# A change to a kernel

A Trainium2 kernel in raw Bass for eight cores. Each change is traced through the code before it is run; then its result is given, and at the end why.

## The inputs

The reference program's inputs, by name, type and shape, before any split over the cores:

~~~text
L0_attn_x: float32 [8, 2048, 1024]
L0_attn_Wq: float32 [1024, 1024]
L0_attn_Wk: float32 [1024, 1024]
L0_attn_Wv: float32 [1024, 1024]
L0_attn_Wo: float32 [1024, 1024]
L0_ffn_ln_gamma: float32 [1024]
L0_ffn_ln_beta: float32 [1024]
L0_ffn_fc1_q: int32 [1024, 4096]
L0_ffn_fc1_scales: float32 [8, 4096]
L0_ffn_fc1_bias: float32 [4096]
L0_ffn_fc2_q: int32 [4096, 1024]
L0_ffn_fc2_scales: float32 [32, 1024]
L0_ffn_fc2_bias: float32 [1024]
~~~

## The kernel

This version passes the check below. Parts that the changes do not touch are left out, as marked.

~~~python
import numpy as np
from contextlib import ExitStack
import concourse.bass as bass
import concourse.mybir as mybir
from concourse.bass_utils import run_bass_kernel_spmd
F32 = mybir.dt.float32
BF16 = mybir.dt.bfloat16
I32 = mybir.dt.int32
AF = mybir.ActivationFunctionType
ALU = mybir.AluOpType
P = 128
T = 2048
D = 1024
FF = 4096
TB = 512
NTB = 4
NP = 8
NU = 32
NFB = 16
# ... lines 20 to 37 left out
WO_O = 8192
RW_N = 19456
FW_O = [0, 8192]
# ... lines 41 to 54 stand in the diff
    if _p % 2 == 0:
        CHUNKS += [("v", _p // 2, 0), ("v", _p // 2, 1)]
CHUNKS += [("o", _j, 0) for _j in range(8)]
CI = {c: i for i, c in enumerate(CHUNKS)}
NCH = len(CHUNKS)
def cast_slots():
    out = {u: [] for u in range(NU)}
# ... lines 62 to 72 left out
def build_nc():
    nc = bass.Bass("TRN2", target_bir_lowering=False)
    def dram(nm, shape, dt=F32, kind="ExternalInput"):
        return nc.dram_tensor(nm, shape, dt, kind=kind).ap()
    x_in = dram("x_in", [T, D])
    xt = dram("xt", [D, T])
    wq = dram("wq", [NP, P, 1024])
    wk = dram("wk", [NP, P, 1024])
    wv = dram("wv", [4, P, 2048])
    wo = dram("wo", [8, P, 1024])
    fc1q = dram("fc1q", [NFB, P, 2048], I32)
    fc2q = dram("fc2q", [NFB, P, 2048], I32)
    s1 = dram("s1", [NFB, 2048])
    s2 = dram("s2", [NFB, 2048])
    b1 = dram("b1", [P, 32])
    b2 = dram("b2", [P, 8])
    lng = dram("lng", [P, 8])
    lnb = dram("lnb", [P, 8])
    identf = dram("identf", [P, P])
# ... lines 92 to 97 stand in the diff
    sbuf = lambda nm, shape, dt=F32: es.enter_context(nc.sbuf_tensor(nm, shape, dt))
    sem = lambda nm: es.enter_context(nc.semaphore(nm))
    with es:
        RX = sbuf("RX", [P, 16384])
        RH = sbuf("RH", [P, 16384])
        RW = sbuf("RW", [P, RW_N])
        ident = sbuf("ident", [P, P])
# ... lines 105 to 117 left out
        XB = RX[:].bitcast(BF16)
        HB = RH[:].bitcast(BF16)
        WB = RW[:].bitcast(BF16)
        WI = RW[:].bitcast(I32)
        def rh(o, n):
            return RH[:, o:o + n]
        def rw(o, n):
            return RW[:, o:o + n]
        def bank(b, o=0, n=512):
            return PS[:, 512 * b + o:512 * b + o + n]
        def hi_t(R, tb, kt, o=0, n=512):
            a = tb * 8192 + kt * 1024 + o
            return R[:, a:a + n]
        def lo_t(R, tb, kt, o=0, n=512):
            a = tb * 8192 + kt * 1024 + 512 + o
            return R[:, a:a + n]
        def tiles(R, tb, kt, n, lo):
            a = tb * 8192 + kt * 1024
            return R[:, a:a + n * 1024].rearrange("r (k w) -> r k w", k=n)[
                :, :, 512 * lo:512 * lo + 512]
        def split_at(ci):
            kind, i, c = CHUNKS[ci]
            if kind == "q":
                h = 2 * (WQ_O + 1024 * (i % 2))
            elif kind == "k":
                h = 2 * (WK_O + 1024 * (i % 2))
            elif kind == "o":
# ... lines 145 to 149 left out
        def fw_at(dc):
            fb, c = divmod(dc, 4)
            h = 2 * FW_O[fb % 2] + (c // 2) * 4096 + (c % 2) * 1024
            return h, h + 2048
        def ex(e, o=0, n=512):
# ... lines 155 to 167 stand in the diff
        bst = sem("bst")
        lst = sem("lst")
        lse = sem("lse")
        rst = sem("rst")
        st2 = sem("st2")
        hrw = sem("hrw")
# ... lines 174 to 186 stand in the diff
        vd = sem("vd")
        ad = sem("ad")
        ktd = sem("ktd")
# ... lines 190 to 206 left out
        orl = [sem("orl%d" % i) for i in range(NTB)]
# ... lines 208 to 211 left out
        dlo = sem("dlo")
        ymm = sem("ymm")
        yac = sem("yac")
# ... lines 215 to 225 stand in the diff
        fst = [sem("fst%d" % i) for i in range(NEX)]
        LDC = 16 * 6
        LASTN = 4 * (NFB - 1)
        block = es.enter_context(nc.Block())
        @block.sync
# ... lines 231 to 242 stand in the diff
                if dc >= 2:
                    sync.wait_ge(dlo, dc - 1)
                q, sc = (fc1q, s1) if c < 2 else (fc2q, s2)
                sync.dma_start(out=WI[:, DQ_O[s]:DQ_O[s] + 1024],
                               in_=q[fb][:, 1024 * (c % 2):1024 * (c % 2) + 1024]
                               ).then_inc(dql[s], 16)
# ... lines 249 to 266 stand in the diff
                    sync.wait_ge(wlo, ci - 1)
                src = {"q": wq, "k": wk, "v": wv, "o": wo}[kind]
                sync.dma_start(out=rw(SG_O + 1024 * (ci % 2), 1024),
                               in_=src[i][:, 1024 * c:1024 * c + 1024]
                               ).then_inc(wsl[ci % 2], 16)
            load_x_rows(0)
            sync.dma_start(out=ident[:], in_=identf).then_inc(ldc, 16)
            load_dq(0)
            load_dq(1)
            sync.dma_start(out=gs[:], in_=lng).then_inc(ldc, 16)
            sync.dma_start(out=bs[:], in_=lnb).then_inc(ldc, 16)
            sync.dma_start(out=b1s[:], in_=b1).then_inc(ldc, 16)
# ... lines 279 to 308 stand in the diff
                               ).then_inc(exl[e % NEX], 16)
                sync.dma_start(out=ex(e, 512), in_=z_sc[nt, tb]
                               ).then_inc(exl[e % NEX], 16)
            for u in range(NU):
                p, b = divmod(u, 4)
                if u == 0:
                    for ci in SPLIT[1]:
                        load_chunk(ci)
                if 1 <= u < NU - 1:
                    for ci in SPLIT[u + 1]:
                        load_chunk(ci)
                if u == 29:
# ... lines 321 to 330 stand in the diff
                    sync.dma_start(out=o_sc[p, b],
                                   in_=HB[:, 2 * OS_O + 1024 * (u % 2):
                                          2 * OS_O + 1024 * (u % 2) + 1024]
                                   ).then_inc(ost[u % 2], 16)
                if p == 7:
                    sync.wait_ge(kd, 28 + b + 1)
                    sync.wait_ge(ost[b % 2], 16 * ((24 + b) // 2 + 1))
                    sync.dma_start(
                        out=XB[:, b * 8192:b * 8192 + 7 * 1024]
# ... lines 340 to 345 stand in the diff
                sync.dma_start(out=outt[nt * P:nt * P + P, TB * tb:TB * tb + TB], in_=ex(e)
# ... lines 347 to 355 stand in the diff
                sync.wait_ge(fst[i], 16 * len(range(i, 32, NEX)))
        @block.gpsimd
        def _(gpsimd):
            def split_lo(ci):
                h, l = split_at(ci)
                gpsimd.wait_ge(whi, ci + 1)
                gpsimd.tensor_tensor(WB[:, l:l + 1024], rw(SG_O + 1024 * (ci % 2), 1024),
                                     WB[:, h:h + 1024], ALU.subtract).then_inc(wlo, 1)
# ... lines 364 to 394 stand in the diff
                for k in range(2):
                    gpsimd.dma_start(
                        out=st_sc[k].rearrange("(i r) -> r i", r=P),
# ... lines 398 to 430 stand in the diff
                vector.tensor_tensor(t, y, y, ALU.mult)
                vector.drain()
                vector.tensor_tensor(t, t, a, ALU.mult)
                vector.drain()
                vector.tensor_scalar(t, t, -0.5, 1.5, ALU.mult, ALU.add)
                vector.drain()
                vector.tensor_tensor(out, t, y, ALU.mult)
                vector.drain()
# ... lines 439 to 446 stand in the diff
                    vector.bn_aggr(MV[:, 2 * i:2 * i + 2], BN[:])
                    vector.drain()
                mv = MV[:, 8 * b:8 * b + 8].rearrange("r (i k) -> r i k", k=2)
                a = AV[:, 8 * b:8 * b + 8]
                vector.tensor_scalar_add(a[:, 0:4].unsqueeze(2), mv[:, :, 1:2], EPS_LN)
                vector.drain()
                vector.scalar_tensor_tensor(a[:, 4:8].unsqueeze(2), a[:, 0:4].unsqueeze(2),
                                            EPS_LN, mv[:, :, 1:2], ALU.mult, ALU.add)
                vector.tensor_copy(SR[:, 4 * b:4 * b + 4].unsqueeze(2), mv[:, :, 0:1])
                vector.drain()
                vector.engine_nop().then_inc(lst, 1)
                vector.wait_ge(lse, b + 1)
                newton(LT[:, 0:8], a, LT[:, 16:24], NW[:, 8 * b:8 * b + 8])
                vector.tensor_copy(SR[:, 16 + 4 * b:20 + 4 * b], NW[:, 8 * b:8 * b + 4])
                vector.drain()
# ... lines 462 to 478 stand in the diff
                vector.scalar_tensor_tensor(
                    rw(DQ_O[s], 1024), WI[:, DQ_O[s]:DQ_O[s] + 1024], -128.0,
                    rw(DQ_O[s] + 1024, 1024), ALU.add, ALU.mult).then_inc(dsc, 1)
            def y_lo(n):
                for ft in range(2):
# ... lines 484 to 486 left out
                    vector.tensor_tensor(WB[:, yb + 512:yb + 1024],
                                         rw(YT_O + 512 * (yi % 2), 512),
                                         WB[:, yb:yb + 512], ALU.subtract).then_inc(ylo, 1)
            def z_add(n, nt):
                zi = 8 * n + nt
                z = rh(4096 * (n % 4) + 512 * nt, 512)
                vector.wait_ge(zd, zi + 1)
                if n < 4:
                    vector.tensor_scalar(z, bank(zbank(zi)), 1.0, b2s[:, nt:nt + 1],
                                         ALU.mult, ALU.add).then_inc(zev, 1)
# ... lines 497 to 513 stand in the diff
                vector.tensor_scalar_min(rh(TQ_O, 512), bank(0), CLIP).then_inc(qmn, 1)
            def max_q(u):
                vector.wait_ge(qln, u + 1)
                if u >= 2:
                    vector.wait_ge(cd, 2 * (u - 2) + 2)
                vector.scalar_tensor_tensor(
                    rh(QB_O + 512 * (u % 2), 512), rh(TQ_O, 512), EPS_PHI, bank(0),
                    ALU.add, ALU.max).then_inc(qev, 1)
            def min_k(u):
                vector.wait_ge(kd, u + 1)
                vector.tensor_scalar_min(rh(TK_O, 512), bank(1), CLIP).then_inc(kmn, 1)
            def max_k(u):
# ... lines 526 to 528 left out
                vector.scalar_tensor_tensor(
                    rh(KB_O + 512 * (u % 2), 512), rh(TK_O, 512), EPS_PHI, bank(1),
                    ALU.add, ALU.max).then_inc(kev, 1)
            def masks(u):
                if u >= 1:
                    vector.wait_ge(cd, 2 * u)
                for i in range(2):
                    vector.wait_ge(ad, 2 * u + i + 1)
                    vector.tensor_tensor(rh(AM_O + 512 * i, 512), bank(3 + i), mask[:],
                                         ALU.mult).then_inc(aev, 1)
            def states(u):
                b = u % 4
                for c in range(4):
# ... lines 542 to 547 left out
                    for h in range(2):
# ... lines 549 to 553 left out
                        else:
                            vector.tensor_tensor(new, RH[r0:r1, st(j - 1):st(j - 1) + 65],
                                                 src, ALU.add)
                    vector.drain()
                vector.engine_nop().then_inc(sev, 1)
            def divide(u):
                if u >= 1:
                    vector.wait_ge(dd, u)
                for i in range(2):
                    vector.wait_ge(cd, 2 * u + i + 1)
                    g = bank(6 + i, 0, 260).rearrange("r (g e) -> r g e", e=65)
                    vector.tensor_scalar_add(DN[:, 4 * i:4 * i + 4].unsqueeze(2),
                                             g[:, :, 64:65], EPS_DEN)
                vector.drain()
                vector.reciprocal(DN[:, 8:16], DN[:, 0:8])
                vector.drain()
                for i in range(2):
                    g = bank(6 + i, 0, 260).rearrange("r (g e) -> r g e", e=65)
                    inst = vector.tensor_tensor(
                        rh(NM_O, 512).rearrange("r (g e) -> r g e", e=128)[
                            :, :, 64 * i:64 * i + 64],
                        g[:, :, 0:64],
                        DN[:, 8 + 4 * i:12 + 4 * i].unsqueeze(2).broadcast_to([P, 4, 64]),
                        ALU.mult)
                    if i == 1:
                        inst.then_inc(nev, 1)
            def o_parts(u):
                p, b = divmod(u, 4)
                if p == 7:
                    return hi_t(XB, b, 7), lo_t(XB, b, 7)
                o = 2 * OS_O + 1024 * (u % 2)
                return HB[:, o:o + 512], HB[:, o + 512:o + 1024]
            def o_lo(u):
# ... lines 587 to 614 stand in the diff
                if n == 0:
                    dequant(2)
# ... lines 617 to 644 stand in the diff
                vector.wait_ge(zsp[tb], 16)
            vector.memset(rh(V_O, 4160).rearrange("r (g e) -> r g e", e=65)[:, :, 64:65], 1.0)
            vector.drain()
# ... lines 648 to 651 left out
            for u in range(NU):
                nu = u + 1
                masks(u)
                if nu < NU:
                    min_q(nu)
                states(u)
                if nu < NU:
                    max_q(nu)
                divide(u)
                if nu < NU:
# ... lines 662 to 676 stand in the diff
                kind, i, c = CHUNKS[ci]
                h, _ = split_at(ci)
                if kind == "q" and i >= 2:
                    scalar.wait_ge(qd, 4 * (i - 1))
                if kind == "k" and i >= 2:
# ... lines 682 to 689 stand in the diff
                    scalar.wait_ge(dlo, 4 * NFB)
                scalar.wait_ge(wsl[ci % 2], 16 * (ci // 2 + 1))
                scalar.copy(WB[:, h:h + 1024], rw(SG_O + 1024 * (ci % 2), 1024)
                            ).then_inc(whi, 1)
            def root(b):
                scalar.wait_ge(lst, b + 1)
                scalar.activation(LT[:, 8:16], AV[:, 8 * b:8 * b + 8], AF.Ln)
                scalar.drain()
                scalar.activation(LT[:, 0:8], LT[:, 8:16], AF.Exp, scale=-0.5
                                  ).then_inc(lse, 1)
            def h_hi(b, kt):
                scalar.wait_ge(gbd, 8 * b + kt + 1)
                scalar.copy(hi_t(XB, b, kt), rh(HT_O + 512 * kt, 512)).then_inc(nhi, 1)
            def dq_hi(dc):
# ... lines 704 to 711 stand in the diff
                    scalar.wait_ge(zd, 32 * (fb - 1))
                scalar.copy(WB[:, h:h + 1024], rw(DQ_O[dc % 2], 1024)).then_inc(dhi, 1)
            def y_act(n):
                fb = n // 4
                for ft in range(2):
                    yi = 2 * n + ft
                    yb = 2 * (Y_O + 1024 * (n % 2) + 512 * ft)
                    scalar.wait_ge(ymm, yi + 1)
                    if yi >= 2:
                        scalar.wait_ge(ylo, yi - 1)
                    scalar.activation(rw(YT_O + 512 * (yi % 2), 512), bank(yi % 2),
                                      AF.Silu, bias=b1s[:, 2 * fb + ft:2 * fb + ft + 1])
                    if n >= 2 and ft == 0:
                        scalar.wait_ge(zd, 8 * (n - 1))
                    scalar.activation(WB[:, yb:yb + 512], bank(yi % 2),
# ... lines 727 to 737 stand in the diff
                                 in_=rh(4096 * tb, 4096).rearrange("r (n t) -> r n t", n=8)
                                 ).then_inc(zsp[tb], 16)
            def soft(done, tmp, at, u, landed):
                scalar.wait_ge(done, u + 1)
                scalar.activation(rh(at, 512), rh(at, 512), AF.Exp)
                scalar.drain()
                scalar.activation(rh(at, 512), rh(at, 512), AF.Ln, bias=1.0
                                  ).then_inc(landed, 1)
            def v_out(v, tt):
                g, b = divmod(v, 4)
                scalar.wait_ge(vd, 4 * v + tt + 1)
                if g >= 1:
                    scalar.wait_ge(cd, 2 * (8 * (g - 1) + 4 + b + 1))
                scalar.copy(rh(v_at(b, tt), 260).rearrange("r (h e) -> r h e", e=65)[:, :, 0:64],
                            bank(2, 0, 256).rearrange("r (h e) -> r h e", e=64)
                            ).then_inc(vev, 1)
            def k_rows(u):
# ... lines 755 to 757 left out
                scalar.copy(rh(KN_O, 512), bank(5)).then_inc(kne, 1)
            def o_hi(u):
                p, b = divmod(u, 4)
                scalar.wait_ge(dd, u + 1)
                if p == 7:
                    h = hi_t(XB, b, 7)
                else:
                    if u >= 2:
                        scalar.wait_ge(ost[u % 2], 16 * (u // 2))
                    o = 2 * OS_O + 1024 * (u % 2)
# ... lines 768 to 783 stand in the diff
                if n == 0:
                    dq_hi(2)
                y_act(n)
                if n < 3:
                    for kt in range(8):
                        h_hi(n + 1, kt)
                if n == 0:
                    dq_hi(3)
                if n == 2:
                    dq_hi(4)
                if n == 3:
                    for dc in (5, 6, 7):
# ... lines 796 to 810 stand in the diff
            for tb in range(2):
                scalar.wait_ge(zsp[tb], 16)
            for tt in range(4):
                v_out(0, tt)
            for u in range(NU):
                nu = u + 1
                nv = nu < NU and (nu // 4) % 2 == 0
# ... lines 818 to 823 left out
                if nu < NU:
# ... lines 825 to 827 left out
                for ci in SPLIT[u]:
                    split_hi(ci)
                if nv:
                    v_out(v, 3)
                if nu < NU:
                    soft(kmn, 0, TK_O, nu, kln)
                if u == NU - 1:
# ... lines 835 to 840 left out
        def _(tensor):
# ... lines 842 to 844 left out
                return tensor.matmul(out, ll, rh_, start=False, stop=stop)
            def proj_q(u, half):
# ... lines 847 to 853 stand in the diff
                        tensor.wait_ge(yac, 8 * NFB)
                w = 2 * (WQ_O + 1024 * (p % 2))
                for kt in range(4 * half, 4 * half + 4):
                    inst = mm3(bank(0), WB[:, w + 128 * kt:w + 128 * kt + 128],
                               WB[:, w + 1024 + 128 * kt:w + 1024 + 128 * kt + 128],
                               hi_t(XB, b, kt), lo_t(XB, b, kt),
                               start=(kt == 0), stop=(kt == 7))
                if half == 1:
                    inst.then_inc(qd, 1)
            def proj_k(u, half):
# ... lines 864 to 870 stand in the diff
                for kt in range(4 * half, 4 * half + 4):
                    inst = mm3(bank(1), WB[:, w + 128 * kt:w + 128 * kt + 128],
                               WB[:, w + 1024 + 128 * kt:w + 1024 + 128 * kt + 128],
                               hi_t(XB, b, kt), lo_t(XB, b, kt),
                               start=(kt == 0), stop=(kt == 7))
                if half == 1:
                    inst.then_inc(kd, 1)
# ... lines 878 to 884 stand in the diff
                for kt in range(8):
                    inst = mm3(bank(2, 0, 256), hi_t(XB, b, kt, 128 * tt, 128),
                               lo_t(XB, b, kt, 128 * tt, 128),
                               WB[:, w + 256 * kt:w + 256 * kt + 256],
                               WB[:, w + 2048 + 256 * kt:w + 2048 + 256 * kt + 256],
                               start=(kt == 0), stop=(kt == 7))
                inst.then_inc(vd, 1)
            def scores(u):
# ... lines 893 to 898 left out
                for c in range(4):
                    for h in range(2):
                        r0, r1 = 64 * h, 64 * h + 64
                        inst = tensor.matmul(
                            bank(3 + h, 128 * c, 128), RH[r0:r1, k + 128 * c:k + 128 * c + 128],
# ... lines 904 to 908 left out
                for c in range(4):
                    inst = tensor.transpose(bank(5, 128 * c, 128), rh(k + 128 * c, 128), ident[:])
                inst.then_inc(ktd, 1)
            def state_steps(u):
                p, b = divmod(u, 4)
# ... lines 914 to 918 left out
                for c in range(4):
                    if not (b == 3 and c == 3):
                        inst = tensor.matmul(
                            bank(6 + c // 2, 130 * (c % 2), 130), rh(KN_O + 128 * c, 128),
                            rh(v_at(b, c) + 130 * (p % 2), 130), start=True, stop=True)
# ... lines 924 to 927 left out
            def outputs(u):
                p, b = divmod(u, 4)
# ... lines 930 to 932 left out
                for c in range(4):
                    first = b == 0 and c == 0
                    for h in range(2):
                        inst = tensor.matmul(
                            bank(6 + h, 65 * c, 65), rh(AM_O + 512 * h + 128 * c, 128),
                            rh(v_at(b, c) + 130 * (p % 2) + 65 * h, 65),
                            start=True, stop=first)
                    for h in range(2):
                        r0, r1 = 64 * h, 64 * h + 64
                        if not first:
                            inst = tensor.matmul(
                                bank(6 + h, 65 * c, 65),
# ... lines 945 to 949 left out
            def turn(u):
                tensor.wait_ge(nev, u + 1)
                for c in range(4):
                    inst = tensor.transpose(bank(5, 128 * c, 128), rh(NM_O + 128 * c, 128),
                                            ident[:])
                inst.then_inc(dd, 1)
            def wo_mm(i, half):
                tb, jt = divmod(i, 8)
                if half == 0:
                    tensor.wait_ge(wlo, CI["o", jt, 0] + 1)
                    tensor.wait_ge(orl[tb], 16)
                    tensor.wait_ge(olo, 28 + tb + 1)
                    if i < 2:
                        tensor.wait_ge([qev, kev][i], NU)
                    else:
                        tensor.wait_ge(gmu, i - 1)
                w = 2 * (WO_O + 1024 * jt)
                for kt in range(4 * half, 4 * half + 4):
                    inst = mm3(bank(i % 2), WB[:, w + 128 * kt:w + 128 * kt + 128],
                               WB[:, w + 1024 + 128 * kt:w + 1024 + 128 * kt + 128],
                               hi_t(XB, tb, kt), lo_t(XB, tb, kt),
# ... lines 971 to 973 left out
            def turn_x(b):
                tensor.wait_ge(hrw, 4 * b + 4)
                for kt in range(8):
                    if 8 * b + kt >= 2:
                        tensor.wait_ge(gbd, 8 * b + kt - 1)
# ... lines 979 to 985 stand in the diff
                w = 2 * FW_O[fb % 2]
                for ft in range(2):
                    yi = 2 * n + ft
                    if yi >= 2:
                        tensor.wait_ge(yac, yi - 1)
                    if tb == 0:
# ... lines 992 to 998 stand in the diff
                                   hi_t(XB, tb, kt), lo_t(XB, tb, kt),
                                   start=(kt == 0), stop=(kt == 7))
                    inst.then_inc(ymm, 1)
            def z_mm(m):
                fb, tb = divmod(m, 4)
                w = 2 * FW_O[fb % 2] + 4096
                for nt in range(8):
                    zi = 8 * m + nt
                    if nt == 0:
                        tensor.wait_ge(dlo, 4 * fb + 4)
# ... lines 1009 to 1015 left out
                    for ft in range(2):
                        a = w + 1024 * ft + 128 * nt
                        yb = 2 * (Y_O + 1024 * (m % 2) + 512 * ft)
                        inst = mm3(bank(zbank(zi)), WB[:, a:a + 128],
                                   WB[:, a + 2048:a + 2048 + 128],
                                   WB[:, yb:yb + 512], WB[:, yb + 512:yb + 1024],
                                   start=(ft == 0), stop=(ft == 1))
                    inst.then_inc(zd, 1)
            tensor.wait_ge(ldc, LDC)
            turn_x(0)
            for n in range(4 * NFB + 1):
                if n < 4 * NFB:
# ... lines 1028 to 1038 left out
            tensor.wait_ge(zev, 32 * NFB)
            for tt in range(4):
                proj_v(0, tt)
            for u in range(NU):
                nu = u + 1
                nv = nu < NU and (nu // 4) % 2 == 0
                v = 4 * (nu // 8) + nu % 4
                if nu < NU:
# ... lines 1047 to 1054 left out
                if nu < NU:
# ... lines 1056 to 1059 left out
                if nu < NU:
# ... lines 1061 to 1068 left out
                if nu < NU:
# ... lines 1070 to 1082 left out
def kernel(L0_attn_x, L0_attn_Wq, L0_attn_Wk, L0_attn_Wv, L0_attn_Wo,
# ... lines 1084 to 1091 left out
    common = {
        "wq": by_rows(L0_attn_Wq, P), "wk": by_rows(L0_attn_Wk, P),
        "wv": by_rows(L0_attn_Wv, 256), "wo": by_rows(L0_attn_Wo, P),
        "fc1q": np.ascontiguousarray(
            i32(L0_ffn_fc1_q).reshape(8, P, NFB, 256).transpose(2, 1, 0, 3).reshape(NFB, P, 2048)),
        "fc2q": np.ascontiguousarray(
            i32(L0_ffn_fc2_q).reshape(NFB, 2, P, D).transpose(0, 2, 1, 3).reshape(NFB, P, 2048)),
        "s1": np.ascontiguousarray(
            f32(L0_ffn_fc1_scales).reshape(8, NFB, 256).transpose(1, 0, 2).reshape(NFB, 2048)),
        "s2": f32(L0_ffn_fc2_scales).reshape(NFB, 2048),
# ... lines 1102 to 1111 left out
    in_maps = [dict(common, x_in=x[b], xt=np.ascontiguousarray(x[b].T))
# ... lines 1113 to 1115 left out
~~~

## The check

Each version is built for the chip and then run in the instruction-level simulator with its race detector on. The run must end, and the outputs must be finite and agree with the reference within bounds. A version can fail by a data race, a semaphore race, a deadlock, NaN or inf, wrong values, a read of memory that it has not written, or a refusal by the build. The simulator fills memory that was never written with NaN and refuses most reads of bytes that still belong to an earlier tile. The race detector takes semaphore waits and drains, with what follows from them, as order. Queue order serves between TensorE's matmuls and transposes, except in the row-tile case below; on another engine it does not order a compute instruction's write after an earlier compute instruction's read, whatever the distance. It also counts as data races, when nothing orders them, two engines on one PSUM bank and 32-partition quadrant, reads included; two matmuls from different row tiles of one tiling mode into one bank and quadrant; and two Pool instructions in which different Q7 cores both read or both write the same 16 partitions, the cores being counted from each operand's start partition. A wait on an engine's compute instruction covers its earlier compute instructions. Most reads of SBUF or PSUM bytes last written under another tensor's name are refused, padding included.

## Change 1, to the kernel above

~~~diff
--- before.py
+++ after.py
@@ -41,14 +41,14 @@
 Y_O = 12288
 YT_O = 14336
 DQ_O = [16384, 4096]
-RT_O = [[6144, 7168, 15360, 18432], [8192, 9216, 10240, 11264]]
+RT_O = [6144, 7168, 15360, 18432]
 HT_O = 12288
-XC_O = [16384, 17408, 15360]
-NXC = 3
-MR_O = [18432, 3072]
-MW_O = [16384, 17408]
-G_O = 6144
-NEX = 6
+XC_O = 6144
+XD_O = 7168
+XR_O = 15360
+XN0 = 8
+XSTEP = 3
+NEX = 10
 CHUNKS = [("q", 0, 0), ("k", 0, 0), ("v", 0, 0), ("v", 0, 1)]
 for _p in range(1, NP):
     CHUNKS += [("q", _p, 0), ("k", _p, 0)]
@@ -92,6 +92,7 @@
     maskw = dram("maskw", [P, 512], BF16)
     outt = dram("outt", [D, T], kind="ExternalOutput")
     st_sc = dram("st_sc", [2, T], kind="Internal")
+    xn_sc = dram("xn_sc", [NTB, 4, P, 2048], BF16, kind="Internal")
     o_sc = dram("o_sc", [NP, NTB, P, 1024], BF16, kind="Internal")
     z_sc = dram("z_sc", [8, NTB, P, TB], kind="Internal")
     es = ExitStack()
@@ -155,13 +156,17 @@
             i = e % NEX
             if i < 4:
                 return rh(12288 + 1024 * i + o, n)
-            return rw(4096 + 1024 * (i - 4) + o, n)
+            return rw([4096, 5120, 6144, 7168, 0, 2048][i - 4] + o, n)
+        def rt(b, tt):
+            if b == 1:
+                return rw(RT_O[tt], 1024)
+            return rh([0, None, 4096, 8192][b] + 1024 * tt, 1024)
         def st(j):
             return ST_O + 65 * (j % 8)
         def v_at(b, tt):
             return V_O + (4 * b + tt) * 260
         ldc = sem("ldc")
-        xnl = [sem("xnl%d" % i) for i in range(8)]
+        xnl = [sem("xnl%d" % i) for i in range(16)]
         wsl = [sem("wsl%d" % i) for i in range(2)]
         whi = sem("whi")
         wlo = sem("wlo")
@@ -174,13 +179,16 @@
         thd = sem("thd")
         gbd = sem("gbd")
         nhi = sem("nhi")
-        nfr = sem("nfr")
-        mrl = [sem("mrl%d" % i) for i in range(2)]
-        xcl = [sem("xcl%d" % i) for i in range(NXC)]
+        nfr = [sem("nfr%d" % i) for i in range(2)]
+        xcl = sem("xcl")
+        xrl = sem("xrl")
         rsb = sem("rsb")
         rmu = sem("rmu")
+        rzi = sem("rzi")
         rhi = sem("rhi")
         rlo = sem("rlo")
+        xst = sem("xst")
+        xrd = [sem("xrd%d" % i) for i in range(NTB)]
         zsp = [sem("zsp%d" % i) for i in range(NTB)]
         qd = sem("qd")
         kd = sem("kd")
@@ -215,11 +223,7 @@
         ylo = sem("ylo")
         zd = sem("zd")
         zev = sem("zev")
-        mwl = [sem("mwl%d" % i) for i in range(2)]
         exl = [sem("exl%d" % i) for i in range(NEX)]
-        esb = sem("esb")
-        emu = sem("emu")
-        epr = sem("epr")
         gsi = sem("gsi")
         gmu = sem("gmu")
         oev = sem("oev")
@@ -231,12 +235,9 @@
         def _(sync):
             def load_x_rows(b):
                 for tt in range(4):
-                    if b >= 2:
-                        sync.wait_ge(thd, [8, 24][b - 2])
                     r = 4 * b + tt
-                    sync.dma_start(out=rw(RT_O[b == 1][tt], 1024),
-                                   in_=x_in[r * P:(r + 1) * P, :]
-                                   ).then_inc(xnl[4 * (b == 1) + tt], 16)
+                    sync.dma_start(out=rt(b, tt), in_=x_in[r * P:(r + 1) * P, :]
+                                   ).then_inc(xnl[r], 16)
             def load_dq(dc):
                 fb, c = divmod(dc, 4)
                 s = dc % 2
@@ -249,18 +250,28 @@
                 sync.dma_start(out=rw(DQ_O[s] + 1024, 1024),
                                in_=sc[fb:fb + 1, 1024 * (c % 2):1024 * (c % 2) + 1024]
                                .partition_broadcast(P)).then_inc(dql[s], 16)
-            def load_stats(at, landed, tb):
-                for k in range(2):
-                    sync.dma_start(
-                        out=rw(at[tb % 2] + 512 * k, 512),
-                        in_=st_sc[k:k + 1, TB * tb:TB * tb + TB].partition_broadcast(P)
-                    ).then_inc(landed[tb % 2], 16)
             def load_xc(m):
                 tb, q4 = divmod(m, 4)
+                if m == 0:
+                    sync.wait_ge(st2, 32)
+                    sync.wait_ge(thd, 32)
+                else:
+                    sync.wait_ge(rlo, m)
+                if q4 == 0:
+                    for k in range(2):
+                        sync.dma_start(
+                            out=rw([XR_O, 18432][k], 512),
+                            in_=st_sc[k:k + 1, TB * tb:TB * tb + TB].partition_broadcast(P)
+                        ).then_inc(xrl, 16)
                 sync.dma_start(
-                    out=rw(XC_O[m % NXC], 1024).rearrange("r (k t) -> r k t", k=2),
+                    out=rw(XC_O, 1024).rearrange("r (k t) -> r k t", k=2),
                     in_=xt[256 * q4:256 * q4 + 256, TB * tb:TB * tb + TB]
-                    .rearrange("(k r) t -> r k t", r=P)).then_inc(xcl[m % NXC], 16)
+                    .rearrange("(k r) t -> r k t", r=P)).then_inc(xcl, 16)
+            def keep_xc(m):
+                tb, q4 = divmod(m, 4)
+                sync.wait_ge(rlo, m + 1)
+                sync.dma_start(out=xn_sc[tb, q4], in_=WB[:, 2 * XD_O:2 * XD_O + 2048]
+                               ).then_inc(xst, 16)
             def load_chunk(ci):
                 kind, i, c = CHUNKS[ci]
                 if ci >= 2:
@@ -279,30 +290,27 @@
             sync.dma_start(out=b2s[:], in_=b2).then_inc(ldc, 16)
             sync.dma_start(out=mask[:], in_=maskw).then_inc(ldc, 16)
             load_x_rows(1)
-            load_dq(2)
-            load_dq(3)
             load_x_rows(2)
             load_x_rows(3)
-            for dc in range(4, 4 * NFB):
+            for dc in range(2, 4 * NFB):
                 load_dq(dc)
-            sync.wait_ge(dlo, 4 * NFB)
-            sync.wait_ge(st2, 32)
-            sync.wait_ge(thd, 32)
-            load_stats(MR_O, mrl, 0)
-            for m in range(NXC):
-                load_xc(m)
+                m, r = divmod(dc - 6 - XN0 + 3, XSTEP)
+                if r == 0 and 0 <= m <= 16:
+                    if m >= 1:
+                        keep_xc(m - 1)
+                    if m < 16:
+                        load_xc(m)
+            sync.wait_ge(rlo, 16)
             load_chunk(0)
             load_chunk(1)
-            sync.wait_ge(zd, 8 * LASTN)
-            load_stats(MR_O, mrl, 1)
-            for m in range(NXC, 16):
-                if m in (6, 10):
-                    sync.wait_ge(rmu, 4 * (m - 6) // 4 + 4)
-                    load_stats(MR_O, mrl, (m - 6) // 4 + 2)
-                sync.wait_ge(rlo, m - NXC + 1)
-                load_xc(m)
-                if m in (8, 9):
-                    load_chunk(m - 6)
+            sync.wait_ge(xst, 16 * 16)
+            for tb in range(NTB):
+                sync.wait_ge(ymm, 2 * (LASTN + tb + 1))
+                sync.dma_start(
+                    out=XB[:, 8192 * tb:8192 * tb + 8192].rearrange("r (q w) -> r q w", q=4),
+                    in_=xn_sc[tb].rearrange("q r w -> r q w")).then_inc(xrd[tb], 16)
+                if tb in (1, 2):
+                    load_chunk(tb + 1)
             def load_ex(e):
                 tb, nt = divmod(e, 8)
                 sync.dma_start(out=ex(e), in_=xt[nt * P:nt * P + P, TB * tb:TB * tb + TB]
@@ -321,10 +329,7 @@
                     for tb in range(NTB):
                         sync.wait_ge(zsp[tb], 16)
                     sync.wait_ge(vd, 64)
-                    sync.wait_ge(rlo, 16)
-                    load_stats(MW_O, mwl, 0)
-                    load_stats(MW_O, mwl, 1)
-                    for e in range(NEX):
+                    for e in range(6):
                         load_ex(e)
                 if u < 28:
                     sync.wait_ge(olo, u + 1)
@@ -340,6 +345,10 @@
                         .rearrange("r (p w) -> r p w", p=7),
                         in_=o_sc[0:7, b].rearrange("p r w -> r p w")
                     ).then_inc(orl[b], 16)
+            sync.wait_ge(kd, NU)
+            sync.wait_ge(wlo, NCH)
+            for e in range(6, NEX):
+                load_ex(e)
             for e in range(32):
                 tb, nt = divmod(e, 8)
                 sync.wait_ge(oev, e + 1)
@@ -347,9 +356,6 @@
                                ).then_inc(fst[e % NEX], 16)
                 f = e + NEX - 2
                 if e >= 2 and f < 32:
-                    if f % 8 == 0 and f >= 16:
-                        sync.wait_ge(emu, f - 8)
-                        load_stats(MW_O, mwl, f // 8)
                     sync.wait_ge(fst[f % NEX], 16 * (f // NEX))
                     load_ex(f)
             for i in range(NEX):
@@ -364,31 +370,29 @@
             def h_lo(b, kt):
                 gpsimd.wait_ge(nhi, 8 * b + kt + 1)
                 gpsimd.tensor_tensor(lo_t(XB, b, kt), rh(HT_O + 512 * kt, 512),
-                                     hi_t(XB, b, kt), ALU.subtract).then_inc(nfr, 1)
+                                     hi_t(XB, b, kt), ALU.subtract).then_inc(nfr[0], 1)
             def dq_lo(dc):
                 h, l = fw_at(dc)
                 gpsimd.wait_ge(dhi, dc + 1)
                 gpsimd.tensor_tensor(WB[:, l:l + 1024], rw(DQ_O[dc % 2], 1024),
                                      WB[:, h:h + 1024], ALU.subtract).then_inc(dlo, 1)
             def x_sub(m):
-                tb = m // 4
-                gpsimd.wait_ge(xcl[m % NXC], 16 * (m // NXC + 1))
-                gpsimd.wait_ge(mrl[tb % 2], 32 * (tb // 2 + 1))
-                t = rw(XC_O[m % NXC], 1024).rearrange("r (k t) -> r k t", k=2)
-                a = rw(MR_O[tb % 2], 512).unsqueeze(1).broadcast_to([P, 2, TB])
+                gpsimd.wait_ge(xcl, 16 * (m + 1))
+                gpsimd.wait_ge(xrl, 32 * (m // 4 + 1))
+                t = rw(XC_O, 1024).rearrange("r (k t) -> r k t", k=2)
+                a = rw(XR_O, 512).unsqueeze(1).broadcast_to([P, 2, TB])
                 gpsimd.tensor_tensor(t, t, a, ALU.subtract).then_inc(rsb, 1)
-            for kt in range(4):
+            dq_lo(0)
+            for kt in range(0, 8, 2):
                 h_lo(0, kt)
-            dq_lo(0)
-            for kt in range(4, 8):
-                h_lo(0, kt)
-            dq_lo(1)
+                if kt == 2:
+                    dq_lo(1)
             dq_lo(2)
-            for kt in range(8):
+            for kt in range(0, 8, 2):
                 h_lo(1, kt)
             dq_lo(3)
             for b in range(2, 4):
-                for kt in range(8):
+                for kt in range(0, 8, 2):
                     h_lo(b, kt)
             gpsimd.wait_ge(rst, 4)
             with nc.allow_non_contiguous_dma(reason="token statistics to rows"):
@@ -398,33 +402,19 @@
                         in_=SR[:, 16 * k:16 * k + 16]).then_inc(st2, 16)
             for dc in range(4, 4 * NFB):
                 dq_lo(dc)
-            for tb in range(NTB):
-                for q4 in range(4):
-                    x_sub(4 * tb + q4)
-                if tb in (1, 2):
-                    split_lo(2 * tb - 2)
-                    split_lo(2 * tb - 1)
+                m, r = divmod(dc - 4 - XN0, XSTEP)
+                if r == 0 and 0 <= m < 16:
+                    x_sub(m)
+            for ci in range(4):
+                split_lo(ci)
             for u in range(NU):
                 for ci in SPLIT[u]:
                     split_lo(ci)
-            def e_sub(e):
-                tb = e // 8
-                gpsimd.wait_ge(exl[e % NEX], 32 * (e // NEX + 1))
-                gpsimd.wait_ge(mwl[tb % 2], 32 * (tb // 2 + 1))
-                if e >= 4:
-                    gpsimd.wait_ge(gmu, e - 3)
-                gpsimd.tensor_tensor(rw(G_O + 512 * (e % 4), 512), ex(e),
-                                     rw(MW_O[tb % 2], 512), ALU.subtract).then_inc(esb, 1)
             def e_add(e):
                 gpsimd.wait_ge(gmu, e + 1)
                 gpsimd.tensor_tensor(ex(e), ex(e), ex(e, 512), ALU.add).then_inc(oev, 1)
-            gpsimd.wait_ge(wlo, NCH)
-            for e in range(4):
-                e_sub(e)
             for e in range(32):
                 e_add(e)
-                if e + 4 < 32:
-                    e_sub(e + 4)
         @block.vector
         def _(vector):
             def newton(y, a, t, out):
@@ -439,8 +429,8 @@
             def row_stats(b):
                 for tt in range(4):
                     i = 4 * b + tt
-                    vector.wait_ge(xnl[4 * (b == 1) + tt], 16 * max(1, b))
-                    xn = rw(RT_O[b == 1][tt], 1024)
+                    vector.wait_ge(xnl[i], 16)
+                    xn = rt(b, tt)
                     vector.bn_stats(BN[:, 0:6], xn[:, 0:512])
                     vector.bn_stats(BN[:, 6:12], xn[:, 512:1024])
                     vector.drain()
@@ -462,17 +452,27 @@
                 vector.engine_nop().then_inc(rst, 1)
                 for tt in range(4):
                     i = 4 * b + tt
-                    xn = rw(RT_O[b == 1][tt], 1024)
+                    xn = rt(b, tt)
                     vector.tensor_scalar(xn, xn, MV[:, 2 * i:2 * i + 1],
                                          NW[:, 8 * b + 4 + tt:8 * b + 5 + tt],
                                          ALU.subtract, ALU.mult).then_inc(hrw, 1)
             def h_out(b, kt):
                 vector.wait_ge(thd, 8 * b + kt + 1)
                 if b >= 1:
-                    vector.wait_ge(nfr, 8 * (b - 1) + kt + 1)
+                    vector.wait_ge(nfr[kt % 2], 4 * (b - 1) + kt // 2 + 1)
                 vector.tensor_scalar(rh(HT_O + 512 * kt, 512), bank(6 + kt % 2),
                                      gs[:, kt:kt + 1], bs[:, kt:kt + 1], ALU.mult, ALU.add
                                      ).then_inc(gbd, 1)
+            def h_lo(b, kt):
+                vector.wait_ge(nhi, 8 * b + kt + 1)
+                vector.tensor_tensor(lo_t(XB, b, kt), rh(HT_O + 512 * kt, 512),
+                                     hi_t(XB, b, kt), ALU.subtract).then_inc(nfr[1], 1)
+            def h_all(b):
+                for kt in range(8):
+                    h_out(b, kt)
+                    if kt >= 2 and kt % 2 == 0:
+                        h_lo(b, kt - 1)
+                h_lo(b, 7)
             def dequant(dc):
                 s = dc % 2
                 vector.wait_ge(dql[s], 32 * (dc // 2 + 1))
@@ -497,17 +497,21 @@
                 else:
                     vector.tensor_tensor(z, bank(zbank(zi)), z, ALU.add).then_inc(zev, 1)
             def x_mul(m):
-                tb = m // 4
+                tb, q4 = divmod(m, 4)
                 vector.wait_ge(rsb, m + 1)
-                t = rw(XC_O[m % NXC], 1024).rearrange("r (k t) -> r k t", k=2)
-                a = rw(MR_O[tb % 2] + 512, 512).unsqueeze(1).broadcast_to([P, 2, TB])
+                t = rw(XC_O, 1024).rearrange("r (k t) -> r k t", k=2)
+                a = rw(18432, 512).unsqueeze(1).broadcast_to([P, 2, TB])
                 vector.tensor_tensor(t, t, a, ALU.mult).then_inc(rmu, 1)
+                vector.drain()
+                z = rh(4096 * tb + 1024 * q4, 1024)
+                vector.scalar_tensor_tensor(z, rw(XC_O, 1024), 2.0, z, ALU.mult, ALU.add)
             def x_lo(m):
-                tb, q4 = divmod(m, 4)
                 vector.wait_ge(rhi, m + 1)
-                t = rw(XC_O[m % NXC], 1024).rearrange("r (k t) -> r k t", k=2)
-                vector.tensor_tensor(tiles(XB, tb, 2 * q4, 2, 1), t,
-                                     tiles(XB, tb, 2 * q4, 2, 0), ALU.subtract
+                if m >= 1:
+                    vector.wait_ge(xst, 16 * m)
+                d = WB[:, 2 * XD_O:2 * XD_O + 2048].rearrange("r (k w) -> r k w", k=2)
+                t = rw(XC_O, 1024).rearrange("r (k t) -> r k t", k=2)
+                vector.tensor_tensor(d[:, :, 512:1024], t, d[:, :, 0:512], ALU.subtract
                                      ).then_inc(rlo, 1)
             def min_q(u):
                 vector.wait_ge(qd, u + 1)
@@ -587,28 +591,16 @@
                 h, l = o_parts(u)
                 vector.wait_ge(ohi, u + 1)
                 vector.tensor_tensor(l, bank(5), h, ALU.subtract).then_inc(olo, 1)
-            def e_pre(e):
-                tb = e // 8
-                g = rw(G_O + 512 * (e % 4), 512)
-                vector.wait_ge(esb, e + 1)
-                vector.tensor_tensor(g, g, rw(MW_O[tb % 2] + 512, 512), ALU.mult
-                                     ).then_inc(emu, 1)
-                vector.drain()
-                vector.scalar_tensor_tensor(g, ex(e, 512), 0.5, g, ALU.mult, ALU.add
-                                            ).then_inc(epr, 1)
             def e_mul(e):
                 vector.wait_ge(gsi, e + 1)
                 vector.wait_ge(wod, e + 1)
-                vector.tensor_tensor(ex(e, 512), bank(e % 2), rw(G_O + 512 * (e % 4), 512),
-                                     ALU.mult).then_inc(gmu, 1)
+                vector.tensor_tensor(ex(e, 512), bank(e % 2), ex(e, 512), ALU.mult
+                                     ).then_inc(gmu, 1)
             row_stats(0)
+            dequant(0)
+            dequant(1)
             vector.wait_ge(ldc, LDC)
-            for kt in range(4):
-                h_out(0, kt)
-            dequant(0)
-            for kt in range(4, 8):
-                h_out(0, kt)
-            dequant(1)
+            h_all(0)
             for n in range(4 * NFB + 1):
                 if n < 3:
                     row_stats(n + 1)
@@ -617,28 +609,26 @@
                 if n < 4 * NFB:
                     y_lo(n)
                 if n == 0:
-                    for kt in range(8):
-                        h_out(1, kt)
+                    h_all(1)
                     dequant(3)
                 if n == 3:
                     dequant(5)
                 if 4 <= n and n + 4 < 4 * NFB:
                     dequant(n + 4)
-                tb = n - LASTN
-                last = 0 <= tb < NTB
+                m, r = divmod(n - XN0, XSTEP)
+                xc = r == 0 and 0 <= m < 16
                 for j in range(4):
-                    if last:
-                        x_mul(4 * tb + j)
                     if n >= 1:
                         z_add(n - 1, 2 * j)
                         z_add(n - 1, 2 * j + 1)
-                    if last:
-                        x_lo(4 * tb + j)
+                    if xc and j == 1:
+                        x_mul(m)
+                    if xc and j == 3:
+                        x_lo(m)
                     if n == 3 and j in (1, 3):
                         dequant(6 + j // 2)
                 if n in (1, 2):
-                    for kt in range(8):
-                        h_out(n + 1, kt)
+                    h_all(n + 1)
                 if n == 2:
                     dequant(4)
             for tb in range(3):
@@ -662,15 +652,10 @@
                     min_k(nu)
                     max_k(nu)
                 if u == NU - 1:
-                    e_pre(0)
-                    e_pre(1)
                     e_mul(0)
                 o_lo(u)
-            e_pre(2)
             for e in range(1, 32):
                 e_mul(e)
-                if e + 2 < 32:
-                    e_pre(e + 2)
         @block.scalar
         def _(scalar):
             def split_hi(ci):
@@ -682,8 +667,6 @@
                     scalar.wait_ge(kd, 4 * (i - 1))
                 if kind == "v" and i >= 1:
                     scalar.wait_ge(vd, 16 * i)
-                if kind == "o" and i == 0:
-                    scalar.wait_ge(rlo, 16)
                 if ci == 0:
                     scalar.wait_ge(zd, 8 * LASTN)
                 if ci == 2:
@@ -704,8 +687,6 @@
                 fb, c = divmod(dc, 4)
                 h, _ = fw_at(dc)
                 scalar.wait_ge(dsc, dc + 1)
-                if fb == 1 and c == 0:
-                    scalar.wait_ge(thd, 16)
                 if fb >= 2 and c < 2:
                     scalar.wait_ge(ymm, 8 * (fb - 1))
                 if fb >= 2 and c >= 2:
@@ -727,11 +708,12 @@
                                       AF.Silu, bias=b1s[:, 2 * fb + ft:2 * fb + ft + 1]
                                       ).then_inc(yac, 1)
             def x_hi(m):
-                tb, q4 = divmod(m, 4)
                 scalar.wait_ge(rmu, m + 1)
-                scalar.copy(tiles(XB, tb, 2 * q4, 2, 0),
-                            rw(XC_O[m % NXC], 1024).rearrange("r (k t) -> r k t", k=2)
-                            ).then_inc(rhi, 1)
+                if m >= 1:
+                    scalar.wait_ge(xst, 16 * m)
+                d = WB[:, 2 * XD_O:2 * XD_O + 2048].rearrange("r (k w) -> r k w", k=2)
+                scalar.copy(d[:, :, 0:512],
+                            rw(XC_O, 1024).rearrange("r (k t) -> r k t", k=2)).then_inc(rhi, 1)
             def z_spill(tb):
                 scalar.wait_ge(zev, 8 * (LASTN + tb + 1))
                 scalar.dma_start(out=z_sc[:, tb].rearrange("n r t -> r n t"),
@@ -768,16 +750,13 @@
                     h = HB[:, o:o + 512]
                 scalar.copy(h, bank(5)).then_inc(ohi, 1)
             def e_silu(e):
-                scalar.wait_ge(epr, e + 1)
-                g = rw(G_O + 512 * (e % 4), 512)
-                scalar.activation(g, g, AF.Silu).then_inc(gsi, 1)
+                scalar.wait_ge(exl[e % NEX], 32 * (e // NEX + 1))
+                scalar.activation(ex(e, 512), ex(e, 512), AF.Silu, scale=0.5).then_inc(gsi, 1)
             root(0)
-            for kt in range(4):
+            dq_hi(0)
+            dq_hi(1)
+            for kt in range(8):
                 h_hi(0, kt)
-            dq_hi(0)
-            for kt in range(4, 8):
-                h_hi(0, kt)
-            dq_hi(1)
             for n in range(4 * NFB):
                 if n < 3:
                     root(n + 1)
@@ -796,15 +775,15 @@
                         dq_hi(dc)
                 if 4 <= n and n + 4 < 4 * NFB:
                     dq_hi(n + 4)
+                m, r = divmod(n - XN0, XSTEP)
+                if r == 0 and 0 <= m < 16:
+                    x_hi(m)
                 tb = n - LASTN
-                if tb >= 0:
-                    for q4 in range(4):
-                        x_hi(4 * tb + q4)
-                    if tb in (1, 2):
-                        split_hi(2 * tb - 2)
-                        split_hi(2 * tb - 1)
-                    if tb >= 1:
-                        z_spill(tb - 1)
+                if tb in (1, 2):
+                    split_hi(2 * tb - 2)
+                    split_hi(2 * tb - 1)
+                if tb >= 1:
+                    z_spill(tb - 1)
             z_spill(3)
             soft(qmn, 0, TQ_O, 0, qln)
             soft(kmn, 0, TK_O, 0, kln)
@@ -847,7 +826,7 @@
                 p, b = divmod(u, 4)
                 if half == 0:
                     tensor.wait_ge(wlo, CI["q", p, 0] + 1)
-                    tensor.wait_ge(rlo, 4 * b + 4)
+                    tensor.wait_ge(xrd[b], 16)
                     if u >= 1:
                         tensor.wait_ge(qev, u)
                     else:
@@ -864,7 +843,7 @@
                 p, b = divmod(u, 4)
                 if half == 0:
                     tensor.wait_ge(wlo, CI["k", p, 0] + 1)
-                    tensor.wait_ge(rlo, 4 * b + 4)
+                    tensor.wait_ge(xrd[b], 16)
                     if u >= 1:
                         tensor.wait_ge(kev, u)
                 w = 2 * (WK_O + 1024 * (p % 2))
@@ -878,7 +857,7 @@
             def proj_v(v, tt):
                 g, b = divmod(v, 4)
                 tensor.wait_ge(wlo, CI["v", g, 1] + 1)
-                tensor.wait_ge(rlo, 4 * b + 4)
+                tensor.wait_ge(xrd[b], 16)
                 if 4 * v + tt >= 1:
                     tensor.wait_ge(vev, 4 * v + tt)
                 w = 2 * WV_O
@@ -979,7 +958,7 @@
                     for tt in range(4):
                         inst = tensor.transpose(
                             bank(6 + kt % 2, 128 * tt, 128),
-                            rw(RT_O[b == 1][tt] + 128 * kt, 128), ident[:])
+                            rt(b, tt)[:, 128 * kt:128 * kt + 128], ident[:])
                     inst.then_inc(thd, 1)
             def y_mm(n):
                 fb, tb = divmod(n, 4)
@@ -992,7 +971,7 @@
                         tensor.wait_ge(dlo, 4 * fb + 2)
                     for kt in range(8):
                         if fb == 0:
-                            tensor.wait_ge(nfr, 8 * tb + kt + 1)
+                            tensor.wait_ge(nfr[kt % 2], 4 * tb + kt // 2 + 1)
                         a = w + 256 * kt + 128 * ft
                         inst = mm3(bank(yi % 2), WB[:, a:a + 128],
                                    WB[:, a + 2048:a + 2048 + 128],
~~~

### Trace

1. Hunks in diff order.
 - Constants: `RT_O` is now one row of four RW slots. `XC_O` 6144, `XD_O` 7168, `XR_O` 15360, `XN0` 8, `XSTEP` 3, `NEX` 10.
 - DRAM `xn_sc` is added. `ex` gains slots at RW 6144, 7168, 0, 2048. `rt(b, tt)` puts row blocks 0, 2, 3 in RH 0, 4096, 8192.
 - Semaphores: 16 `xnl`, two `nfr`, single `xcl` and `xrl`, new `xst` and `xrd`. The `mrl`, `mwl`, `esb`, `emu`, `epr` set goes.
 - sync: row loads lose their `thd` waits; `load_xc`/`keep_xc` are woven into the dequant loads; `XB` is reloaded from `xn_sc`; residual loads are regrouped.
 - gpsimd: `h_lo` only for even kt; `x_sub` inside the `dq_lo` loop; `e_sub` removed.
 - vector: `h_lo` for odd kt; `x_mul` also adds 2·xn into z in RH; `x_lo` writes `XD_O`; `e_pre` removed.
 - scalar: `x_hi` writes `XD_O`, SiLU runs with scale 0.5, order changes at the start.
 - tensor: `xrd` waits replace `rlo`; `nfr` is indexed by parity; transposes read `rt`.

2. Row buffers. Are the unguarded loads safe? Blocks 0, 2, 3 lie in RH 0–4096, 4096–8192, 8192–12288, block 1 in RW; each is loaded once into bytes not used before, each on its own `xnl`. z for n=1 overwrites RH 4096–8192, but `z_add(1, ...)` runs at vector n=2, and `h_all(2)` at n=1 already waited `thd` 24. The same holds for block 3: `h_all(3)` at n=2, `z_add(2, ...)` at n=3. z for n=3 overwrites `HT_O` (12288); its `zd` comes from TensorE after `y_mm(3)` waited both `nfr` at 16, which follow the `nhi` waits. Closed.

3. Split `nfr`. gpsimd gives kt 0, 2, 4, 6 to `nfr[0]`, vector kt 1, 3, 5, 7 to `nfr[1]`. Both waits use `4*b + kt//2 + 1`, so kt=6 or 7 of b=1 wants 8, the eighth increment. Each semaphore has one incrementing engine. At startup scalar runs `root(0)`, `dq_hi(0)`, `dq_hi(1)`, then `h_hi`; vector runs `row_stats(0)`, `dequant(0)`, `dequant(1)`, `h_all(0)`. No cycle appears.

4. The woven xn pipeline. sync issues `load_xc(m)` after `load_dq(11+3m)`; gpsimd runs `x_sub(m)` after `dq_lo(12+3m)`; vector and scalar handle m at n=8+3m; `keep_xc(m)` follows `load_dq(14+3m)`. Trips: m=0 at dc=11, n=8; m=6 at dc=29, n=26; m=15 at dc=56, n=53, kept at dc=59. Could `keep_xc(m)` starve vector? Up to n=10+3m vector needs dequants through 14+3m, which are already issued. `load_dq(14+3m)` wants `dlo` 13+3m, supplied by `dq_lo(12+3m)` before `x_sub(m)`. No deadlock.

5. Reuse of XC, XD and the statistics. `load_xc(m)` waits `rlo` m; `x_lo` waited `rhi`, and a wait on it covers the earlier vector instruction that reads XC. XD is rewritten only after `xst` 16*m in both `x_hi` and `x_lo`. `keep_xc(m)` needs `rlo` m+1, so two copies never share `xst` in flight. `xcl` and `xrl` are likewise serialized through `rlo`. Closed for m = 0 to 15.

6. The added z access is `vector.scalar_tensor_tensor(z, rw(XC_O, 1024), 2.0, z, ALU.mult, ALU.add)` with `z = rh(4096 * tb + 1024 * q4, 1024)`. The preceding `vector.drain()` orders XC and all earlier z writes before it. Nothing follows it: no drain, no increment. Which `z_add` comes next on the same bytes?
 Iteration n=8+3m adds into block (n-1)%4, and `x_mul` sits after the adds of nt 0–3.
 m=0: n=8, block 3, tb 0: disjoint.
 m=3: n=17, block 0, tb 0, q4 3: z covers nt 6, 7, added at j=3.
 m=6: n=26, block 25%4=1, tb 1, q4 2: z is RH 6144–7168, nt 4 and 5. The next instruction is `z_add(25, 4)`, which reads and writes RH 6144–6656.
 m=15: n=53, block 0, tb 3: disjoint at this point.

7. Is m=6 ordered by something else? `z_add(25, 4)` waits `zd` 205, an increment of TensorE. The most TensorE could have waited for on vector is `zev` 204, from `z_add(25, 3)`, issued before the added instruction. No vector increment stands between. `rmu` is attached to the multiply, before the z update, so it does not help either. The add therefore writes RH 6144–6656, which the previous vector instruction reads and writes, with neither wait nor drain. The check says queue order on VectorE does not order a write after an earlier read at any distance. The Trainium skill's VectorE page also says that the pipeline flush does not make a same-engine read-after-write safe. This race holds on every schedule. m=3 has the same shape two adds later; whether the `zev` wait closes it there depends on bank rotation in left-out lines.

8. sync tail. `load_chunk(0)` and `load_chunk(1)` come after `rlo` 16 but before the `xst` 256 wait, and the former `dlo` 64 wait is gone. `SG_O` is left out. If a staging slot lies at RW 7168, the load would write the bytes that `keep_xc(15)` reads. It stays a suspicion.

9. The `XB` reload waits `xst` 256 and `ymm` 2*(60+tb+1), so both the DRAM copy and the last matmul reads are done; `xrd[tb]` 16 guards the projections. Closed.

10. Output phase. `e_silu` waits `exl` 32 per use; `e_mul` waits `gsi` and `wod`; `e_add` waits `gmu`. 0.5·(z + 2·xn) equals the old 0.5·z + xn, so the arithmetic agrees. Slots 6–9 are loaded after `kd` 32 and `wlo` NCH.

11. Ranking: the hand-overs otherwise trace through, and no stall was found. The unordered update of z against `z_add(25, 4)` is certain from the printed lines and is expected to be reported as a data race; step 8 points the same way.

Verdict before the run: it fails with a data race (chance of passing: 10 in 100).

### Result

The version failed with a data race.

~~~text
RaceCondition: Single-core race (core 0)
READ(RH) without proper synchronization with prior op WRITE(RH) which is DVE instruction #245, but this READ is only synchronized with DVE instructions through #244.
Prior Instruction I-1471 : DVE TensorScalarPtr out=[dt.float32@RH_set:[[16384, 128], [1, 1024]]] in=[dt.float32@RW_set+6144:[[19456, 128], [1, 1024]], 2, dt.float32@RH_set:[[16384, 128], [1, 1024]]] op0=AluOpType.mult reverse0=False op1=AluOpType.add reverse1=False apply_transpose=False is_tensor_scalar_addr=False is_scalar_tensor_tensor=True is_tensor_tensor_scan=False negate_second_output=False 
Current Instruction I-1489 : DVE TensorTensor out=[dt.float32@RH_set:[[16384, 128], [1, 512]]] in=[dt.float32@PS_set+3072:[[4096, 128], [1, 512]], dt.float32@RH_set:[[16384, 128], [1, 512]]] op=AluOpType.add  update:S[zev]++1
~~~

## Trying a fix

Steps 6 and 7 name the fault: nothing follows the update of z. Writer I-1471, DVE #245, is that update in `x_mul(0)`, RH 0–1024; reader I-1489 is `z_add(8, 0)`. #244 is the multiply. A drain covers every m. Step 8's staging reuse, likely at `XD_O`, gets its `xst` wait earlier.

~~~diff
--- before.py
+++ after.py
@@ -302,7 +302,7 @@
                         load_xc(m)
             sync.wait_ge(rlo, 16)
+            sync.wait_ge(xst, 16 * 16)
             load_chunk(0)
             load_chunk(1)
-            sync.wait_ge(xst, 16 * 16)
             for tb in range(NTB):
                 sync.wait_ge(ymm, 2 * (LASTN + tb + 1))
@@ -506,4 +506,5 @@
                 z = rh(4096 * tb + 1024 * q4, 1024)
                 vector.scalar_tensor_tensor(z, rw(XC_O, 1024), 2.0, z, ALU.mult, ALU.add)
+                vector.drain()
             def x_lo(m):
                 vector.wait_ge(rhi, m + 1)
~~~

The drain stands between the z update and every later VectorE access, so both the next add and the add one iteration later are ordered. The moved wait needs only the sixteen copies to `xn_sc`, all issued before it, so it adds no cycle. Neither edit changes a count or a byte of space. The remaining risk is a second fault in the output phase or in left-out lines that the early stop hid. Chance of passing: 80 in 100.

The patched version passed the check.

The run confirms that the drain closes the reported race; the patched version was not run on a chip. The drain cures the fault for every m, and the xn pipeline stays. Moving the `xst` wait was a guess at the left-out `SG_O`, and no run tested it alone. It gives up any overlap of chunk loads 0 and 1 with the last copies to `xn_sc`.

## Why change 1 failed

The check's rule decides: a wait or a drain must order a VectorE read after an earlier VectorE write. Before the change only `z_add` updated z here. Its adds on the same bytes lay four iterations apart, each with a `zev` increment that TensorE could wait for before the next `zd`. The new update has no increment, and `zd` 65 likely rests on `zev` 59, which precedes it.

On a chip, the VectorE page measured stale reads between neighbours and says one intervening op removes them. Four adds stand in this pair, so only the checker objects to it. m=6, with none between, was not run alone.

The trace in hindsight. Steps 6 and 7 decided it: the right instruction and the missing drain, but with a later pair, `z_add(25, 4)` at m=6. That pair is also unordered, yet the message names m=0.

Step 6 asks which add comes next on the same bytes, but for m=0 it stops at "disjoint". That holds only for the adds of iteration n=8: the next add on those bytes is `z_add(8, 0)`, one iteration later. Step 3 is false in "Both waits use `4*b + kt//2 + 1`": `h_out` uses `4 * (b - 1) + kt // 2 + 1`, so kt=6 of b=1 wants 4 there; harmless.

Step 8 was a guess on the left-out `SG_O`. The patched version moved the wait ahead of both loads, so its pass neither confirms nor refutes that doubt.

To carry over. When a change adds a write on VectorE, follow its bytes past the current loop trip to the next access, and check that a drain or a wait covers the write itself and not only the instruction before it.
